# A change to a kernel

A Trainium2 kernel in raw Bass. Each change is traced through the code before it is run; then its result is given, and at the end why.

## The inputs

The reference program's inputs, by name, type and shape:

~~~text
x: float32 [4, 32, 128, 128]
L0_conv_filters: float32 [24, 2, 15, 15]
L0_conv_w1: float32 [32, 768]
L0_conv_b1: float32 [32]
L1_conv_weight: float32 [32, 32, 5, 5]
L2_conv_w1: float32 [32, 128]
L2_conv_b1: float32 [128]
L2_conv_w2: float32 [128, 288]
L2_conv_b2: float32 [288]
L3_conv_weights1: float32 [32, 32, 16, 16]
~~~

## The kernel

This version passes the check below. Parts that the changes do not touch are left out, as marked.

~~~python
import itertools
import math
from contextlib import ExitStack
import numpy as np
import concourse.bass as bass
from concourse import mybir
from concourse.alu_op_type import AluOpType as ALU
F32 = mybir.dt.float32
F16 = mybir.dt.float16
ACT = mybir.ActivationFunctionType
AX = mybir.AxisListType
ABSMAX = bass.bass_isa.ReduceOp.absmax
B, C, H, W = 4, 32, 128, 128
P = 128
HR, WR = H // 2, W // 2
NPIX = HR * WR
SO = 24
KF = 15
TINY = 1e-30
# ... lines 20 to 31 left out
CQ = C // 2
# ... lines 33 to 43 left out
CHUNK = 512
NCH = NPIX // CHUNK
K1 = 9
K2 = 4
TAPS = 9
TILES = 8
PR1, PC1 = HR + 3, WR + 4
FIRST_ROWS = 19
MODES = 16
TILES0 = 3
MARKS = 6
ORDER = (2, 0, 1)
AHEAD = 2 * MARKS
X_RE, X_IM, Y_RE, C_HALF, C_ALL, Y_IM = range(1, MARKS + 1)
PRODUCTS = ((0, 0), (0, 1), (1, 0))
# ... lines 59 to 62 left out
UNITS = 4
COPIES = 4
SEAM = 5
# ... lines 66 to 74 stand in the diff
            return stack.enter_context(nc.sbuf_tensor(name, shape, dt))
        def sem(name):
            return es.enter_context(nc.semaphore(name))
        X = sb("X", [P, B * NPIX])
# ... lines 79 to 91 left out
        rstd = sb("rstd", [P, B])
        shift = sb("shift", [P, B])
# ... lines 94 to 98 left out
        wmax = sb("wmax", [P, 2])
        w1max = sb("w1max", [P, CQ, UNITS])
        frec32 = sb("frec32", [P, 2, C])
# ... lines 102 to 110 stand in the diff
        sqr = sb("sqr", [P, TILES0, CHUNK], F32, s0)
        sqi = sb("sqi", [P, TILES0, CHUNK], F32, s0)
        mag = sb("mag", [P, TILES0, CHUNK], F32, s0)
        mhl = sb("mhl", [P, 2, 2, TILES0, CHUNK], F16, s0)
        patch = sb("patch", [P, 2, 3, TWIDE], F16, s0)
# ... lines 116 to 121 left out
        PH = sb("PH", [P, 2, 2, PR1, PC1], F16, s1)
# ... lines 123 to 131 left out
        W2 = sb("W2", [P, K2 * 4, C], F32, s2)
        W2h = sb("W2h", [P, B, K2, P], F16, s2)
        W2l = sb("W2l", [P, B, K2, P], F16, s2)
# ... lines 135 to 168 stand in the diff
        pw = es.enter_context(nc.psum_tensor("pw", [P, CHUNK], F32))
        w1s = wload[:, 0:CQ * UNITS * C].rearrange("p (q n) -> p q n", q=CQ)
        py16 = py[:, :, :].bitcast(F16)
        fws = sqr[:, :, :].rearrange("p t n -> p (t n)")[:, 0:2 * FSLOTS * C].rearrange("p (a g m) -> p a g m", a=2, m=C)
        re_bank = [pc[:, 0, :], pc[:, 1, :]]
        odd_bank = [pc[:, 2, :], pc[:, 3, :]]
        c_bank = [pn[:, :], pw[:, :]]
        n0 = CQ * UNITS * C
# ... lines 177 to 195 left out
        def cc(name):
            at, n = CONST_AT[name]
            return cst[:, at:at + n]
# ... lines 199 to 255 left out
        norm_ready = sem("norm_ready")
# ... lines 257 to 261 left out
        tile_out = sem("tile_out")
# ... lines 263 to 265 left out
        pool_ready = sem("pool_ready")
        hid_sum = sem("hid_sum")
# ... lines 268 to 288 stand in the diff
        v_chain = sem("v_chain")
        p_chain = sem("p_chain")
        INJOB = 4
        LASTJOB = INJOB + 2 * B
# ... lines 293 to 311 left out
        TILES_BEFORE = [TILES * k for k in range(2 * B + 1)]
        def reflect(engine, rows, link, top=True, bottom=True):
# ... lines 314 to 327 left out
        def _(sp):
# ... lines 329 to 450 left out
            for b in range(2, B):
                sp.wait_ge(x1_part, NCH * (b - 1))
                sp.dma_start(xin[b % 2], xn[:, b * NPIX:(b + 1) * NPIX]).then_inc(xn_in[b % 2], 16)
# ... lines 454 to 479 stand in the diff
        @block.gpsimd
        def _(gp):
            steps = [0]
            def link(ins):
                steps[0] += 1
                ins.then_inc(p_chain, 1)
                gp.wait_ge(p_chain, steps[0])
# ... lines 487 to 494 left out
            gp.wait_ge(fmax_ready, 1)
            nc.gpsimd.partition_all_reduce(fall[:, :], fmax[:, :], P, ABSMAX).then_inc(fall_ready, 1)
            gp.wait_ge(wmax_ready, 1)
            nc.gpsimd.partition_all_reduce(wall[:, 0:1], wmax[:, 0:1], P, ABSMAX).then_inc(wall_ready, 1)
            def rows(n, parts, i):
# ... lines 500 to 577 left out
            for b in range(2):
                gp.wait_ge(xn_in[b], 16 * NCH)
                for n in range(NCH):
                    gp.wait_ge(w1x_ready, (NG - 2) * CQ + b * NCH + n + 1)
                    xc = X[:, b * NPIX + n * CHUNK:b * NPIX + (n + 1) * CHUNK]
# ... lines 583 to 586 left out
            def low_part(k):
                layer, b = JOBS[k]
                s = k % 2
                if k > 0:
                    gp.wait_ge(hi_done, 2 * (k + 1))
                    nc.gpsimd.tensor_tensor(PH[:, s, 1, 1:1 + HR, 1:1 + WR],
                                            t32[:, :].rearrange("p (r w) -> p r w", w=WR),
                                            PH[:, s, 0, 1:1 + HR, 1:1 + WR], ALU.subtract).then_inc(lo_done, 1)
                rows = PH[:, s, :, :, :]
                if k == 0 or k >= B + 2:
                    return
                if layer == 2:
                    link(nc.gpsimd.memset(rows[:, :, 0:1, :], 0.0))
                    link(nc.gpsimd.memset(rows[:, :, 1 + HR:PR1, :], 0.0))
                    link(nc.gpsimd.memset(rows[:, :, :, 0:1], 0.0))
                    nc.gpsimd.memset(rows[:, :, :, 1 + WR:PC1], 0.0).then_inc(bordered, 1)
                    return
                gp.wait_ge(lo_done, k + 1)
                reflect(nc.gpsimd, rows, link).then_inc(bordered, 1)
# ... lines 606 to 612 stand in the diff
                act.wait_ge(var_ready, j + 1)
                nc.scalar.activation(std[:, 0:n], var[:, 0:n], ACT.Sqrt).then_inc(std_ready, 1)
            root(0, 1)
            act.wait_ge(norm_ready, 1)
            act.wait_ge(zeros_set, 2)
            raw = X[:, 0:BLOCK[0][1] * W].rearrange("p (r w t) -> p r w t", t=2, w=WR)
            nc.scalar.activation(area(0, 0, 0, WR), raw[:, :, :, 0], ACT.Identity, bias=shift[:, 0:1],
                                 scale=rstd[:, 0:1]).then_inc(first_hi, 1)
            act.wait_ge(first_diff, 1)
            nc.scalar.activation(area(1, 0, 0, DWID), diff, ACT.Identity, scale=rstd[:, 0:1]).then_inc(first_hi, 1)
            nc.scalar.activation(area(2, 0, 0, WR), diff1, ACT.Identity, scale=rstd[:, 0:1]).then_inc(first_hi, 1)
            act.wait_ge(wrec_ready, 1)
            for i, (to, w) in enumerate(zip(by_kind(w1hl[:, :, 0, :]), by_kind(w1s))):
                nc.scalar.activation(to, w, ACT.Identity, scale=w1col[:, i:i + 1]).then_inc(w1_hi, 1)
# ... lines 627 to 677 left out
            def high_part(k):
# ... lines 679 to 688 left out
                parts = ((0, FIRST_ROWS - 1, hi_first), (FIRST_ROWS - 1, HR, hi_done)) if k == 0 else ((0, HR, hi_done), )
                for r0, r1, signal in parts:
                    nc.scalar.activation(PH[:, k % 2, 0, 1 + r0:1 + r1, 1:1 + WR],
                                         xb[:, r0 * WR:r1 * WR].rearrange("p (r w) -> p r w", w=WR),
                                         ACT.Identity, bias=sh, scale=r).then_inc(signal, 1)
                if k:
                    nc.scalar.activation(t32[:, :], xb, ACT.Identity, bias=sh, scale=r).then_inc(hi_done, 1)
            high_part(0)
            root(INJOB, 1)
            act.wait_ge(norm_ready, INJOB + 1)
            for b in range(2, B):
                xb = X[:, b * NPIX:(b + 1) * NPIX]
                nc.scalar.activation(xb, xb, ACT.Identity, bias=shift[:, b:b + 1],
                                     scale=rstd[:, b:b + 1]).then_inc(in_done, 1)
            for k in range(1, 2 * B):
                high_part(k)
# ... lines 705 to 714 stand in the diff
            def link(ins):
                steps[0] += 1
                ins.then_inc(v_chain, 1)
                ve.wait_ge(v_chain, steps[0])
            def batch_stats(b, loaded=None):
                for i in range(NCH):
                    if loaded is not None and i % (NCH // 4) == 0:
                        ve.wait_ge(loaded[i // (NCH // 4)], 16)
# ... lines 723 to 733 left out
            def finish_norm(j, n, done=None, first=0):
                r, sh = rstd[:, first:first + n], shift[:, first:first + n]
                if 1 <= j <= 3:
                    ve.wait_ge(sums_in[j - 1], 32 if j == 3 else 16)
                    m = 4 if j == 2 else 8
                    to = red[:, 0:n, :].rearrange("p n s -> p (n s)")
                    link(nc.vector.tensor_reduce(to, gath[:, 0:2 * n * m].rearrange("p (m s) -> p s m", m=m),
                                                 AX.X, ALU.add))
                    link(nc.vector.tensor_scalar(to, to, 1.0 / m, None, ALU.mult))
                else:
                    ve.wait_ge(group_sums, j + 1)
                    link(nc.vector.tensor_copy(red[:, 0:n, :].rearrange("p n s -> p (n s)"), pn[:, 0:2 * n]))
                link(nc.vector.tensor_tensor(var[:, 0:n], red[:, 0:n, 0], red[:, 0:n, 0], ALU.mult))
                link(nc.vector.tensor_tensor(var[:, 0:n], red[:, 0:n, 1], var[:, 0:n], ALU.subtract))
                nc.vector.tensor_scalar(var[:, 0:n], var[:, 0:n], 0.0, EPS, ALU.max, ALU.add).then_inc(var_ready, 1)
                ve.wait_ge(std_ready, j + 1)
                link(nc.vector.reciprocal(r, std[:, 0:n]))
                ins = nc.vector.scalar_tensor_tensor(sh, red[:, 0:n, 0], -1.0, r, ALU.mult, ALU.mult)
                if done is None:
                    link(ins)
                else:
                    ins.then_inc(done, 1)
# ... lines 756 to 974 left out
                nc.vector.tensor_scalar(hid[:, :], pw[:, 8:9], cc("vb1"), 0.0, ALU.add, ALU.max).then_inc(hid_ready, 1)
            def filters(b):
                ve.wait_ge(k_sum, b + 1)
                link(nc.vector.tensor_tensor(k9[:, :], pw[:, 16:16 + TAPS], cc("vb2"), ALU.add))
# ... lines 979 to 991 left out
                flat = W2[:, :, :].rearrange("p n c -> p (n c)")
                fh = W2h[:, b, :, :].rearrange("p s m -> p (s m)")
                link(nc.vector.tensor_copy(fh, flat))
                nc.vector.tensor_tensor(W2l[:, b, :, :].rearrange("p s m -> p (s m)"), flat, fh,
                                        ALU.subtract).then_inc(filters_ready, 1)
            def evict(k, i0, i1):
                layer, b = JOBS[k]
                scale = lscale[:, 0:1] if layer == 1 else kscale[:, b:b + 1]
                for i in range(i0, i1):
                    ve.wait_ge(tile_done, TILES_BEFORE[k] + i + 1)
# ... lines 1002 to 1007 left out
                    for n, (acc, ps, to) in enumerate(todo):
                        ins = nc.vector.scalar_tensor_tensor(xb[to, :], acc[ps, :], scale[to, :], xb[to, :],
                                                             ALU.mult, ALU.add)
                        if n == len(todo) // 2 - 1:
                            link(ins)
# ... lines 1013 to 1018 stand in the diff
                layer, b = JOBS[k]
                at = b * NPIX + i * CHUNK
                ve.wait_ge(tile_out, FREE + TILES_BEFORE[k] + i + 1)
                ins = nc.vector.bn_stats(out_stats(b)[:, i, :] if layer == 1 else bst[:, i, :], X[:, at:at + CHUNK])
                if layer == 1:
                    ins.then_inc(x2_stat, 1)
                return ins
            for k in range(2 * B):
# ... lines 1027 to 1052 left out
                    filters(FILTER_IMAGE[k])
                last = tile_stats(k, NCH - 1)
                if JOBS[k][0] == 2:
# ... lines 1056 to 1154 stand in the diff
            nc.tensor.sem_inc(tile_out, FREE)
            nc.tensor.sem_inc(square_done, 2)
# ... lines 1157 to 1163 stand in the diff
                                       mom[:, 0:n, :].rearrange("p n s -> p (n s)"), start=True, stop=True)
                if pooled:
                    ins = nc.tensor.matmul(pn[:, 2:4], cc("channel"), mom[:, 0:1, :].rearrange("p n s -> p (n s)"),
                                           start=True, stop=True)
                ins.then_inc(group_sums, 1)
# ... lines 1169 to 1172 left out
                last = nc.tensor.matmul(pw[:, i:i + 1], frows[0:1, i, :], cc("one")[0:1, :], start=True, stop=True)
# ... lines 1174 to 1176 left out
            def zeros(to, start, stop):
                return nc.tensor.matmul(to, zero16[:, :], zero16[:, :].unsqueeze(1).broadcast_to([P, 4, P]),
                                        start=start, stop=stop)
# ... lines 1180 to 1344 left out
            for k in range(2 * B):
# ... lines 1346 to 1358 left out
                tiles(k, 5, 1)
                tiles(k, 6, 2)
# ... lines 1361 to 1419 stand in the diff
        at += n
    return where, at
CONST_AT, CONST_COLS = _const_columns()
def _shape_constants():
    p = np.arange(P)
    chan, ph = p % C, p // C
    parts = {}
# ... lines 1427 to 1438 left out
    for q in range(4):
        for s in range(K2):
            for a in range(2):
                for e in range(2):
                    dy = 2 * (s // 2) + q // 2 - (2 - a) + 1
                    dx = 2 * (s % 2) + q % 2 - (2 - e) + 1
# ... lines 1445 to 1467 stand in the diff
def _row_pairs(v):
    v = v.reshape(B, C, 2, YH, 2, W).transpose(1, 2, 4, 0, 3, 5)
    return np.ascontiguousarray(v).reshape(P, B * NPIX)
def _filters(f):
    out = np.zeros((P, 2, FSLOTS, 2, C), f.dtype)
# ... lines 1473 to 1478 left out
        for kt in range(2):
# ... lines 1480 to 1495 left out
    one = w.reshape(C, C, SO).transpose(1, 2, 0)
# ... lines 1497 to 1521 left out
def kernel(x, L0_conv_filters, L0_conv_w1, L0_conv_b1, L1_conv_weight, L2_conv_w1, L2_conv_b1, L2_conv_w2,
# ... lines 1523 to 1526 left out
    parts = _shape_constants()
    parts["b1"] = np.tile(np.asarray(L0_conv_b1), 4)[:, None]
    parts["vb1"] = np.asarray(L2_conv_b1)[:, None]
    parts["vb2"] = np.tile(np.asarray(L2_conv_b2).reshape(C, TAPS), (4, 1))
# ... lines 1531 to 1537 stand in the diff
        "xn": _phases(x),
        "fw": _filters(np.asarray(L0_conv_filters)),
        "w1": _mix(np.asarray(L0_conv_w1)),
        "lw": _blocks(np.asarray(L1_conv_weight)),
        "v1": np.ascontiguousarray(L2_conv_w1),
        "v2": np.ascontiguousarray(np.tile(np.asarray(L2_conv_w2).reshape(P, C, TAPS).transpose(0, 2, 1),
                                           (1, 1, 4))).reshape(P, TAPS * P),
# ... lines 1545 to 1559 stand in the diff
~~~

## The check

Each version is built for the chip and then run in the instruction-level simulator with its race detector on. The run must end, and the outputs must be finite and agree with the reference within bounds. A version can fail by a data race, a semaphore race, a deadlock, NaN or inf, wrong values, a read of memory that it has not written, or a refusal by the build. The simulator fills memory that was never written with NaN and refuses most reads of bytes that still belong to an earlier tile.

## Change 1, to the kernel above

~~~diff
--- before.py
+++ after.py
@@ -66,9 +66,12 @@
 CHUNKS = ((0, 4), (4, 8), (8, 16), (16, 24), (24, 32))
 FREE = 10
 TT = NPIX // P
-IBAS = 4
-INVERSE = [(b, n) for n0, n1 in ((0, IBAS), (IBAS, NCH)) for b in range(B) for n in range(n0, n1)]
-def build(nc, xt, xn, fw, w1, lw, v1, v2, w3, w3n, const, basis, ibasis, out):
+WIDE = 3 * 4 * CHUNK
+GROUPS = NCH
+ACT_TILES = (0, 1, 3)
+BLOCKS = 4
+INVERSE = [(2 * p + b, 2 * g + c) for p in range(2) for g in range(BLOCKS) for c in range(2) for b in range(2)]
+def build(nc, xt, xn, fw, w1, lw, v1, v2, w3, w3n, const, trig, rows_f, rows_i, out):
     es = ExitStack()
     with es:
         def sb(name, shape, dt=F32, stack=es):
@@ -102,9 +105,13 @@
         w1col = sb("w1col", [P, 2])
         wall = sb("wall", [P, 2])
         wrec = sb("wrec", [P, 2])
-        wload = sb("wload", [P, (IBAS - 1) * 4 * CHUNK])
+        wload = sb("wload", [P, WIDE])
         HL = sb("HL", [P, TILES0 * AREA * ROW + 16], F16)
         mv3 = sb("mv3", [P, B, 2])
+        w3max = sb("w3max", [P, 5])
+        w3all = sb("w3all", [P, 1])
+        w3rec = sb("w3rec", [P, 1])
+        oscale = sb("oscale", [P, 1])
         zero16 = sb("zero16", [P, P], F16)
         s0 = ExitStack()
         HL1 = sb("HL1", [P, TILES0 * AREA1 * ROW + 16], F16, s0)
@@ -135,34 +142,32 @@
         s2.close()
         s1.close()
         s3 = ExitStack()
+        rowi = sb("rowi", [P, BLOCKS, 2, 8, 2, P], F16, s3)
         G = sb("G", [P, 2, B * C], F32, s3)
         XX = sb("XX", [P, 2, B, 2, C], F32, s3)
-        WW = sb("WW", [P, 2, C, 2, C], F32, s3)
         R = sb("R", [P, 2, B, C], F32, s3)
-        LL = sb("LL", [P, 2, 2, 4, C], F32, s3)
-        LLhl = sb("LLhl", [P, B, 2, 4, 4 * C], F16, s3)
-        w3max = sb("w3max", [P, 1], F32, s3)
-        w3all = sb("w3all", [P, 1], F32, s3)
-        w3rec = sb("w3rec", [P, 1], F32, s3)
-        oscale = sb("oscale", [P, 1], F32, s3)
-        ident16 = sb("ident16", [P, P], F16, s3)
+        RH = sb("RH", [P, 2, 2, B * C], F16, s3)
         s4 = ExitStack()
-        WL = sb("WL", [P, 2, 2, C * C], F32, s4)
-        xg = sb("xg", [P, 2, B, P], F32, s4)
-        xhl = sb("xhl", [P, 2, 2, B * P], F16, s4)
+        xg = sb("xg", [P, B, CHUNK], F32, s4)
+        xhl = sb("xhl", [P, 2, 2, B, CHUNK], F16, s4)
         xT = sb("xT", [P, 2, 2 * B * P], F16, s4)
+        Z = sb("Z", [P, 2, 2, CHUNK], F16, s4)
         s4.close()
-        prod = sb("prod", [P, 2, C, 2 * C], F32, s3)
+        prod = sb("prod", [P, 2, 2, C, 2 * C], F32, s3)
+        V = sb("V", [P, BLOCKS, 2, CHUNK], F16, s3)
         s3.close()
         def by_kind(v):
             n = v.shape[2] // UNITS
             return [v[:, :, u0 * n:u1 * n] for u0, u1 in ((0, 2), (2, 4))]
         hl_flat = HL[:, :].bitcast(F32)
         xin = [hl_flat[:, 0:NPIX], wload[:, 0:NPIX]]
-        ibas = [v.bitcast(F16).rearrange("p (h m n) -> p h m n", h=2, m=4)
-                for v in [hl_flat[:, 0:4 * CHUNK]]
-                + [wload[:, i * 4 * CHUNK:(i + 1) * 4 * CHUNK] for i in range(IBAS - 1)]]
-        bas = hl_flat[:, 4 * CHUNK:8 * CHUNK].bitcast(F16).rearrange("p (s h n) -> p s h n", s=4, h=2)
+        WL = wload[:, 0:4 * C * C].rearrange("p (k t n) -> p k t n", k=2, t=2)
+        rowf = wload[:, 4 * C * C:WIDE].bitcast(F16).rearrange("p (s t h m) -> p s t h m", s=2, t=4, h=2)
+        WW = hl_flat[:, 0:4 * C * C].rearrange("p (k o t i) -> p k o t i", k=2, o=C, t=2)
+        trig_at = HL[:, 8 * C * C:8 * C * C + 256 + 4 * 256 + P]
+        colf = trig_at[:, 0:256].rearrange("p (r e h n) -> p r e h n", r=2, e=2, h=2)
+        coli = trig_at[:, 256:1280].rearrange("p (e h n) -> p e h n", e=2, h=2)
+        ident16 = trig_at[:, 1280:1280 + P]
         pc = es.enter_context(nc.psum_tensor("pc", [P, 4, CHUNK], F32))
         py = es.enter_context(nc.psum_tensor("py", [P, 2, CHUNK], F32))
         pn = es.enter_context(nc.psum_tensor("pn", [P, CHUNK], F32))
@@ -268,21 +273,31 @@
         hid_ready = sem("hid_ready")
         k_sum = sem("k_sum")
         w3_in = sem("w3_in")
-        bas_in = [sem(f"bas_in{i}") for i in range(4)]
-        ibas_in = [sem(f"ibas_in{i}") for i in range(IBAS)]
+        trig_in = sem("trig_in")
+        rowf_in = [sem(f"rowf_in{i}") for i in range(2)]
+        rowi_in = [sem(f"rowi_in{i}") for i in range(BLOCKS)]
         w3max_ready = sem("w3max_ready")
         w3all_ready = sem("w3all_ready")
-        ident_ready = sem("ident_ready")
-        xg_norm = sem("xg_norm")
+        ww_ready = sem("ww_ready")
         xg_hi = sem("xg_hi")
         xg_ready = sem("xg_ready")
         xT_done = sem("xT_done")
-        xT_out = sem("xT_out")
-        spec_tile = sem("spec_tile")
-        spec_done = sem("spec_done")
+        xT_act = sem("xT_act")
+        xT_dve = sem("xT_dve")
+        col_tile = sem("col_tile")
+        z_hi = sem("z_hi")
+        z_lo = sem("z_lo")
+        row_group = sem("row_group")
         G_ready = sem("G_ready")
         Gn_ready = sem("Gn_ready")
-        LL_ready = sem("LL_ready")
+        XX_ready = sem("XX_ready")
+        XX_copied = sem("XX_copied")
+        prod_ready = sem("prod_ready")
+        reduced = sem("reduced")
+        R_ready = sem("R_ready")
+        v_done = sem("v_done")
+        v_hi = sem("v_hi")
+        v_lo = sem("v_lo")
         inv_done = sem("inv_done")
         inv_out = sem("inv_out")
         saved = sem("saved")
@@ -454,26 +469,23 @@
             sp.wait_ge(y_out, NG + 1)
             sp.dma_start(v1s[:, :], v1).then_inc(v_in, 16)
             sp.dma_start(v2s[:, :, :].rearrange("p t m -> p (t m)"), v2).then_inc(v_in, 16)
+            def row_table(q):
+                sp.dma_start(rowf[:, q % 2, :, :, :].rearrange("p t h m -> p (t h m)"), rows_f[q]).then_inc(rowf_in[q % 2], 16)
             sp.wait_ge(x1_done, 2)
-            for s in range(4):
-                sp.dma_start(bas[:, s, :, :].rearrange("p h n -> p (h n)"), basis[s]).then_inc(bas_in[s], 16)
-            for s in range(IBAS):
-                sp.dma_start(ibas[s].rearrange("p h m n -> p (h m n)"), ibasis[s]).then_inc(ibas_in[s], 16)
-            sp.wait_ge(tile_out, FREE + TILES_BEFORE[2 * B])
             for kt in range(2):
                 sp.dma_start(WL[:, kt, 0, :], w3[kt]).then_inc(w3_in, 16)
                 sp.dma_start(WL[:, kt, 1, :], w3n[kt]).then_inc(w3_in, 16)
-            with sp.Fori(1, TT // 4) as t4:
-                for s in range(4):
-                    sp.wait_ge(spec_tile, 4 * t4 + (s - 3))
-                    sp.dma_start(bas[:, s, :, :].rearrange("p h n -> p (h n)"),
-                                 basis[bass.ds(4 * t4 + s, 1)].rearrange("o p n -> (o p) n")
-                                 ).then_inc(bas_in[s], 16)
+            sp.dma_start(trig_at, trig).then_inc(trig_in, 16)
+            row_table(0)
+            row_table(1)
+            sp.wait_ge(tile_out, FREE + TILES_BEFORE[2 * B])
+            for g in range(BLOCKS):
+                sp.dma_start(rowi[:, g, :, :, :, :].rearrange("p k n h m -> p (k n h m)"), rows_i[g]).then_inc(rowi_in[g], 16)
+            for q in range(2, GROUPS):
+                sp.wait_ge(row_group, q - 1)
+                row_table(q)
             for i, (b, n) in enumerate(INVERSE):
                 sp.wait_ge(inv_out, i + 1)
-                if b == B - 1 and n + IBAS < NCH:
-                    sp.dma_start(ibas[n].rearrange("p h m n -> p (h m n)"), ibasis[n + IBAS]
-                                 ).then_inc(ibas_in[n], 16)
                 cols = slice(b * NPIX + n * CHUNK, b * NPIX + (n + 1) * CHUNK)
                 sp.dma_start(out[:, cols], X[:, cols]).then_inc(saved, 16)
             sp.wait_ge(saved, 16 * len(INVERSE))
@@ -606,7 +618,22 @@
             for k in range(2 * B):
                 low_part(k)
             gp.wait_ge(w3max_ready, 1)
-            nc.gpsimd.partition_all_reduce(w3all[:, :], w3max[:, :], P, ABSMAX).then_inc(w3all_ready, 1)
+            nc.gpsimd.partition_all_reduce(w3all[:, :], w3max[:, 4:5], P, ABSMAX).then_inc(w3all_ready, 1)
+            for kt in range(2):
+                a = WL[:, kt, 0, :].rearrange("p (o i) -> p o i", i=C)
+                n = WL[:, kt, 1, :].rearrange("p (o i) -> p o i", i=C)
+                nc.gpsimd.tensor_tensor(WW[:, kt, :, 0, :], a, n, ALU.add).then_inc(ww_ready, 1)
+                nc.gpsimd.tensor_tensor(WW[:, kt, :, 1, :], a, n, ALU.subtract).then_inc(ww_ready, 1)
+            gp.wait_ge(ww_ready, 4)
+            gp.wait_ge(XX_copied, 1)
+            for b in range(1, B):
+                if b >= 2:
+                    gp.wait_ge(reduced, 2 * (b - 1))
+                for kt in range(2):
+                    nc.gpsimd.tensor_tensor(
+                        prod[:, b % 2, kt, :, :], WW[:, kt, :, :, :].rearrange("p o t i -> p o (t i)"),
+                        XX[:, kt, b, :, :].rearrange("p t i -> p (t i)").unsqueeze(1).broadcast_to([P, C, 2 * C]),
+                        ALU.mult).then_inc(prod_ready, 1)
         @block.scalar
         def _(act):
             def root(j, n):
@@ -705,10 +732,42 @@
                 if 2 <= k < B + 2:
                     root(job(k + 2), 1)
             root(LASTJOB, B)
-            with act.Fori(0, TT // 2) as t2:
-                for s in range(2):
-                    act.wait_ge(xT_done, 2 * t2 + (s + 1 + 2))
-                    nc.scalar.activation(xT[:, s, :], py16[:, s, :], ACT.Identity).then_inc(xT_out, 1)
+            act.wait_ge(norm_ready, LASTJOB + 1)
+            def high_chunk(q, b):
+                if b == 0 and q >= 2:
+                    act.wait_ge(xT_done, 4 * (q - 1))
+                nc.scalar.activation(xhl[:, q % 2, 0, b, :], X[:, b * NPIX + q * CHUNK:b * NPIX + (q + 1) * CHUNK],
+                                     ACT.Identity, bias=shift[:, b:b + 1], scale=rstd[:, b:b + 1]).then_inc(xg_hi, 1)
+            def columns_high(q):
+                act.wait_ge(col_tile, 4 * (q + 1))
+                if q >= 2:
+                    act.wait_ge(row_group, q - 1)
+                nc.scalar.activation(Z[:, q % 2, 0, :], pc[:, q % 4, :], ACT.Identity).then_inc(z_hi, 1)
+            for b in range(B):
+                high_chunk(0, b)
+            for q in range(GROUPS):
+                for n, tt in enumerate(ACT_TILES):
+                    t = 4 * q + tt
+                    act.wait_ge(xT_done, t + 1)
+                    if t >= 2:
+                        act.wait_ge(col_tile, t - 1)
+                    nc.scalar.activation(xT[:, t % 2, :], py16[:, t % 2, :], ACT.Identity).then_inc(xT_act, 1)
+                    if n == 0 and q >= 1:
+                        columns_high(q - 1)
+                    if q + 1 < GROUPS:
+                        high_chunk(q + 1, n)
+                if q + 1 < GROUPS:
+                    high_chunk(q + 1, B - 1)
+            columns_high(GROUPS - 1)
+            act.wait_ge(XX_ready, 4)
+            nc.scalar.activation(XX[:, :, :, :, :].rearrange("p k b t c -> p (k b t c)"), pn[:, :],
+                                 ACT.Identity).then_inc(XX_copied, 1)
+            for p in range(2):
+                for g in range(BLOCKS):
+                    act.wait_ge(v_done, 4 * p + g + 1)
+                    if p == 1:
+                        act.wait_ge(inv_done, 4 * (g + 1))
+                    nc.scalar.activation(V[:, g, 0, :], py[:, g % 2, :], ACT.Identity).then_inc(v_hi, 1)
         @block.vector
         def _(ve):
             steps = [0]
@@ -1013,6 +1072,15 @@
                     ins.then_inc(tile_out, 1)
                     if i > 0:
                         tile_stats(k, i - 1)
+                    if k == 2 * B - 2 and i % 2 == 1:
+                        weight_max(i // 2)
+            def weight_max(i):
+                if i == 0:
+                    ve.wait_ge(w3_in, 64)
+                link(nc.vector.tensor_reduce(w3max[:, i:i + 1], WL[:, i // 2, i % 2, :], AX.X, ALU.max,
+                                             apply_absolute_value=True))
+                if i == 3:
+                    nc.vector.tensor_reduce(w3max[:, 4:5], w3max[:, 0:4], AX.X, ALU.max).then_inc(w3max_ready, 1)
             def out_stats(b):
                 return bstx[:, b * NCH:(b + 1) * NCH, :] if b < B - 1 else bst[:, NCH:2 * NCH, :]
             def tile_stats(k, i):
@@ -1056,99 +1124,94 @@
                     link(last)
                     link(nc.vector.bn_aggr(mv3[:, JOBS[k][1], :], bst[:, 0:NCH, :].rearrange("p n s -> p (n s)")))
             moments_of(mv3, B)
-            finish_norm(LASTJOB, B)
-            nc.vector.tensor_copy(ident16[:, :], cc("ident")).then_inc(ident_ready, 1)
-            for part, (t0, t1) in enumerate([(0, 4), (4, 8), (8, 11), (11, TT // 2)]):
-                with ve.Fori(t0, t1) as t2:
-                    for s in range(2):
-                        ve.wait_ge(xT_done, 2 * t2 + (s + 1))
-                        for b in range(B):
-                            last = nc.vector.tensor_scalar(
-                                xg[:, s, b, :], X[:, bass.ds(t2 * (2 * P) + (b * NPIX + s * P), P)],
-                                rstd[:, b:b + 1], shift[:, b:b + 1], ALU.mult, ALU.add)
-                        last.then_inc(xg_norm, 1)
-                        ve.wait_ge(xg_norm, 2 * t2 + (s + 1))
-                        tile = xg[:, s, :, :].rearrange("p b n -> p (b n)")
-                        nc.vector.tensor_copy(xhl[:, s, 0, :], tile).then_inc(xg_hi, 1)
-                        ve.wait_ge(xg_hi, 2 * t2 + (s + 1))
-                        nc.vector.tensor_tensor(xhl[:, s, 1, :], tile, xhl[:, s, 0, :],
-                                                ALU.subtract).then_inc(xg_ready, 1)
-                if part == 0:
-                    ve.wait_ge(w3_in, 64)
-                    nc.vector.tensor_reduce(w3max[:, :], WL[:, :, :, :].rearrange("p k t n -> p (k t n)"), AX.X,
-                                            ALU.max, apply_absolute_value=True).then_inc(w3max_ready, 1)
-                elif part == 1:
-                    ve.wait_ge(w3all_ready, 1)
-                    link(nc.vector.tensor_scalar(w3all[:, :], w3all[:, :], TINY, None, ALU.max))
-                    nc.vector.tensor_scalar(oscale[:, :], w3all[:, :], 1.0 / H, None, ALU.mult)
-                    link(nc.vector.reciprocal(w3rec[:, :], w3all[:, :]))
-                    link(nc.vector.tensor_scalar(w3rec[:, :], w3rec[:, :], 0.5, None, ALU.mult))
-                if part >= 2:
-                    kt = part - 2
-                    a = WL[:, kt, 0, :].rearrange("p (o i) -> p o i", i=C)
-                    n = WL[:, kt, 1, :].rearrange("p (o i) -> p o i", i=C)
-                    nc.vector.tensor_tensor(WW[:, kt, :, 0, :], a, n, ALU.add)
-                    link(nc.vector.tensor_tensor(WW[:, kt, :, 1, :], a, n, ALU.subtract))
-            ve.wait_ge(spec_done, 1)
-            cosw = cc("cosw").rearrange("p (k g) -> p k g", k=2)
-            sinw = cc("sinw").rearrange("p (k g) -> p k g", k=2)
-            for sgn in range(2):
-                tab = sinw if sgn else cosw
-                for g in range(4):
-                    for kt in range(2):
-                        gk = G[:, kt, :].rearrange("p (b c) -> p b c", b=B)
-                        acc = pc[:, 2 * sgn + kt, :].rearrange("p (b g c) -> p b g c", b=B, g=4)
-                        if sgn == 0 and g == 0:
-                            ins = nc.vector.tensor_scalar(gk, acc[:, :, g, :], tab[:, kt, g:g + 1], None, ALU.mult)
-                        else:
-                            ins = nc.vector.scalar_tensor_tensor(gk, acc[:, :, g, :], tab[:, kt, g:g + 1], gk,
-                                                                 ALU.mult, ALU.add)
-                        if sgn == 1 and g == 3:
-                            ins.then_inc(G_ready, 1)
-                    if not (sgn == 1 and g == 3):
-                        link(ins)
+            finish_norm(LASTJOB, B, norm_ready)
+            ve.wait_ge(norm_ready, LASTJOB + 1)
+            def low_chunks(q, b0):
+                for b in range(b0, b0 + 2):
+                    last = nc.vector.tensor_scalar(
+                        xg[:, b, :], X[:, b * NPIX + q * CHUNK:b * NPIX + (q + 1) * CHUNK],
+                        rstd[:, b:b + 1], shift[:, b:b + 1], ALU.mult, ALU.add)
+                link(last)
+                for b in range(b0, b0 + 2):
+                    ve.wait_ge(xg_hi, 4 * q + b + 1)
+                    nc.vector.tensor_tensor(xhl[:, q % 2, 1, b, :], xg[:, b, :], xhl[:, q % 2, 0, b, :],
+                                            ALU.subtract).then_inc(xg_ready, 1)
+            def columns_low(q):
+                ve.wait_ge(z_hi, q + 1)
+                nc.vector.tensor_tensor(Z[:, q % 2, 1, :], pc[:, q % 4, :], Z[:, q % 2, 0, :],
+                                        ALU.subtract).then_inc(z_lo, 1)
+            low_chunks(0, 0)
+            low_chunks(0, 2)
+            for q in range(GROUPS):
+                if q + 1 < GROUPS:
+                    low_chunks(q + 1, 0)
+                if q >= 1:
+                    columns_low(q - 1)
+                t = 4 * q + 2
+                ve.wait_ge(xT_done, t + 1)
+                ve.wait_ge(col_tile, t - 1)
+                nc.vector.tensor_copy(xT[:, t % 2, :], py16[:, t % 2, :]).then_inc(xT_dve, 1)
+                if q + 1 < GROUPS:
+                    low_chunks(q + 1, 2)
+            columns_low(GROUPS - 1)
+            ve.wait_ge(w3all_ready, 1)
+            link(nc.vector.tensor_scalar(w3all[:, :], w3all[:, :], TINY, None, ALU.max))
+            nc.vector.tensor_scalar(oscale[:, :], w3all[:, :], 1.0 / H, None, ALU.mult)
+            link(nc.vector.reciprocal(w3rec[:, :], w3all[:, :]))
+            link(nc.vector.tensor_scalar(w3rec[:, :], w3rec[:, :], 0.5, None, ALU.mult))
+            ve.wait_ge(row_group, GROUPS)
+            for kt, acc in enumerate((pn, pw)):
+                nc.vector.tensor_scalar(G[:, kt, :], acc[:, 0:P], 1.0 / H, None, ALU.mult).then_inc(G_ready, 1)
             ve.wait_ge(G_ready, 2)
             ve.wait_ge(Gn_ready, 1)
+            xx = pn[:, :].rearrange("p (k b t c) -> p k b t c", k=2, b=B, t=2)
             for kt in range(2):
-                nc.vector.tensor_scalar(XX[:, kt, :, 0, :], G[:, kt, :].rearrange("p (b c) -> p b c", b=B),
-                                        w3rec[:, 0:1], None, ALU.mult)
-                last = nc.vector.tensor_scalar(XX[:, kt, :, 1, :],
-                                               pn[:, kt * P:(kt + 1) * P].rearrange("p (b c) -> p b c", b=B),
-                                               w3rec[:, 0:1], None, ALU.mult)
+                nc.vector.tensor_scalar(xx[:, kt, :, 0, :], G[:, kt, :].rearrange("p (b c) -> p b c", b=B),
+                                        w3rec[:, 0:1], None, ALU.mult).then_inc(XX_ready, 1)
+                nc.vector.tensor_scalar(xx[:, kt, :, 1, :],
+                                        py[:, 0, kt * P:(kt + 1) * P].rearrange("p (b c) -> p b c", b=B),
+                                        w3rec[:, 0:1], None, ALU.mult).then_inc(XX_ready, 1)
+            ve.wait_ge(XX_ready, 4)
+            ve.wait_ge(ww_ready, 4)
+            def reduce_modes(b, kt):
+                if b >= 1:
+                    ve.wait_ge(prod_ready, 2 * (b - 1) + kt + 1)
+                nc.vector.tensor_reduce(R[:, kt, b, :], prod[:, b % 2, kt, :, :], AX.X, ALU.add).then_inc(reduced, 1)
+                if kt == 0:
+                    return
+                ve.wait_ge(reduced, 2 * (b + 1))
+                link(nc.vector.tensor_copy(RH[:, :, 0, b * C:(b + 1) * C], R[:, :, b, :]))
+                nc.vector.tensor_tensor(RH[:, :, 1, b * C:(b + 1) * C], R[:, :, b, :], RH[:, :, 0, b * C:(b + 1) * C],
+                                        ALU.subtract).then_inc(R_ready, 1)
+            def rows_low(p, g):
+                ve.wait_ge(v_hi, 4 * p + g + 1)
+                nc.vector.tensor_tensor(V[:, g, 1, :], py[:, g % 2, :], V[:, g, 0, :], ALU.subtract).then_inc(v_lo, 1)
+            def add(i0):
+                for i in range(i0, i0 + 4):
+                    b, n = INVERSE[i]
+                    ve.wait_ge(inv_done, i + 1)
+                    xc = X[:, b * NPIX + n * CHUNK:b * NPIX + (n + 1) * CHUNK]
+                    nc.vector.scalar_tensor_tensor(xc, pc[:, i % 4, :], oscale[:, 0:1], xc,
+                                                   ALU.mult, ALU.add).then_inc(inv_out, 1)
+            for kt in range(2):
+                last = nc.vector.tensor_tensor(
+                    prod[:, 0, kt, :, :], WW[:, kt, :, :, :].rearrange("p o t i -> p o (t i)"),
+                    xx[:, kt, 0, :, :].rearrange("p t i -> p (t i)").unsqueeze(1).broadcast_to([P, C, 2 * C]),
+                    ALU.mult)
             link(last)
-            def mix_modes(b):
+            for b in range(2):
                 for kt in range(2):
-                    last = nc.vector.tensor_tensor(
-                        prod[:, kt, :, :], WW[:, kt, :, :, :].rearrange("p o t i -> p o (t i)"),
-                        XX[:, kt, b, :, :].rearrange("p t i -> p (t i)").unsqueeze(1).broadcast_to([P, C, 2 * C]),
-                        ALU.mult)
-                link(last)
-                link(nc.vector.tensor_reduce(R[:, :, b, :], prod[:, :, :, :], AX.X, ALU.add))
-                for sgn in range(2):
-                    tab = cc("sin" if sgn else "cos").rearrange("p (k g) -> p k g", k=2)
-                    for kt in range(2):
-                        last = nc.vector.tensor_tensor(
-                            LL[:, sgn, kt, :, :], R[:, kt, b, :].unsqueeze(1).broadcast_to([P, 4, C]),
-                            tab[:, kt, :].unsqueeze(2).broadcast_to([P, 4, C]), ALU.mult)
-                link(last)
-                flat = LL[:, :, :, :, :].rearrange("p s k g o -> p (s k g o)")
-                parts = LLhl[:, b, :, :, :].rearrange("p h m n -> p h (m n)")
-                link(nc.vector.tensor_copy(parts[:, 0, :], flat))
-                ins = nc.vector.tensor_tensor(parts[:, 1, :], flat, parts[:, 0, :], ALU.subtract)
-                ins.then_inc(LL_ready, 1)
-            def add(i):
-                b, n = INVERSE[i]
-                ve.wait_ge(inv_done, i + 1)
-                xc = X[:, b * NPIX + n * CHUNK:b * NPIX + (n + 1) * CHUNK]
-                nc.vector.scalar_tensor_tensor(xc, pc[:, i % 4, :], oscale[:, 0:1], xc,
-                                               ALU.mult, ALU.add).then_inc(inv_out, 1)
-            mix_modes(0)
-            for b in range(1, B):
-                mix_modes(b)
-                for i in range((b - 1) * IBAS, b * IBAS):
-                    add(i)
-            for i in range((B - 1) * IBAS, len(INVERSE)):
-                add(i)
+                    reduce_modes(b, kt)
+            for p in range(2):
+                rows_low(p, 0)
+                rows_low(p, 1)
+                for g in range(BLOCKS):
+                    add(16 * p + 4 * g)
+                    if g + 2 < BLOCKS:
+                        rows_low(p, g + 2)
+                    if p == 0 and g < 3:
+                        for b, kt in (((2, 0), (2, 1)), ((3, 0), ), ((3, 1), ))[g]:
+                            reduce_modes(b, kt)
         @block.tensor
         def _(pe):
             nc.tensor.sem_inc(conv_done, AHEAD)
@@ -1157,7 +1220,6 @@
             nc.tensor.sem_inc(c_read, 1)
             nc.tensor.sem_inc(y_zero, CQ // 2)
             nc.tensor.sem_inc(y_out, 1)
-            nc.tensor.sem_inc(xT_done, 2)
             def stats(j, n, pooled=False):
                 pe.wait_ge(moments, j + 1)
                 ins = nc.tensor.matmul(pn[:, 0:2 * n], cc("rows" if j == 0 else "channel" if j == INJOB else "group"),
@@ -1361,59 +1423,97 @@
                 if FILTER_IMAGE[k] is not None:
                     taps_sum(FILTER_IMAGE[k])
             stats(LASTJOB, B)
-            pe.wait_ge(tile_out, FREE + TILES_BEFORE[2 * B])
-            for m in range(4):
-                zeros(pc[:, m, :], True, False)
-            def transposes(t, s):
-                pe.wait_ge(xg_ready, t + 1)
+            pe.wait_ge(trig_in, 16)
+            def transposes(t):
+                pe.wait_ge(xg_ready, 4 * (t // 4 + 1))
+                if t >= 2:
+                    column_data(t - 2)
+                pixels = slice(t % 4 * P, (t % 4 + 1) * P)
                 for i in range(2 * B):
-                    last = nc.tensor.transpose(py16[:, s % 2, i * P:(i + 1) * P],
-                                               xhl[:, s % 2, i // B, i % B * P:(i % B + 1) * P], ident16[:, :])
+                    last = nc.tensor.transpose(py16[:, t % 2, i * P:(i + 1) * P],
+                                               xhl[:, t // 4 % 2, i // B, i % B, pixels], ident16)
                 last.then_inc(xT_done, 1)
-            def spectrum(t, s, t4):
-                pe.wait_ge(xT_out, t + 1)
-                pe.wait_ge(bas_in[s], t4 * 16 + 16)
-                for m in range(4):
-                    for wt, h in ((0, 0), (0, 1), (1, 0)):
-                        last = nc.tensor.matmul(pc[:, m, :], bas[:, s, wt, m * P:(m + 1) * P],
-                                                xT[:, s % 2, h * B * P:(h + 1) * B * P], start=False, stop=False)
-                last.then_inc(spec_tile, 1)
-            pe.wait_ge(ident_ready, 1)
-            transposes(0, 0)
-            with pe.Fori(0, TT // 4 - 1) as t4:
-                for s in range(4):
-                    transposes(t4 * 4 + (s + 1), (s + 1) % 4)
-                    spectrum(t4 * 4 + s, s, t4)
-            t4 = TT // 4 - 1
-            for s in range(4):
-                if s < 3:
-                    transposes(t4 * 4 + s + 1, s + 1)
-                spectrum(t4 * 4 + s, s, t4)
-            for m in range(4):
-                last = zeros(pc[:, m, :], False, True)
-            last.then_inc(spec_done, 1)
+            def column_data(t):
+                q, tt = t // 4, t % 4
+                if tt in ACT_TILES:
+                    pe.wait_ge(xT_act, 3 * q + ACT_TILES.index(tt) + 1)
+                else:
+                    pe.wait_ge(xT_dve, q + 1)
+            def column_transform(t):
+                q = t // 4
+                column_data(t)
+                if t % 4 == 0 and q >= 4:
+                    pe.wait_ge(z_lo, q - 3)
+                data = xT[:, t % 2, :].rearrange("p (h b g c) -> p h b g c", h=2, b=B, g=4)
+                for e in range(2):
+                    for wt, h in PRODUCTS:
+                        for j in range(4):
+                            last = nc.tensor.matmul(pc[32 * j:32 * j + 32, q % 4, t % 4 * P:(t % 4 + 1) * P],
+                                                    colf[:, j // 2, e, wt, :], data[:, h, :, 2 * (j % 2) + e, :],
+                                                    start=e == wt == h == 0, stop=e == wt == 1)
+                last.then_inc(col_tile, 1)
+            def row_transform(q):
+                pe.wait_ge(z_lo, q + 1)
+                pe.wait_ge(rowf_in[q % 2], 16 * (q // 2 + 1))
+                for tt in range(4):
+                    for kt, acc in enumerate((pn, pw)):
+                        for wt, h in PRODUCTS:
+                            last = nc.tensor.matmul(acc[:, 0:P], rowf[:, q % 2, tt, wt, kt * P:(kt + 1) * P],
+                                                    Z[:, q % 2, h, tt * P:(tt + 1) * P],
+                                                    start=q == tt == wt == h == 0,
+                                                    stop=q == GROUPS - 1 and tt == 3 and wt == 1)
+                last.then_inc(row_group, 1)
+            transposes(0)
+            for t in range(TT):
+                if t + 1 < TT:
+                    transposes(t + 1)
+                column_transform(t)
+                if t % 4 == 3 and t > 3:
+                    row_transform(t // 4 - 1)
+            row_transform(GROUPS - 1)
             pe.wait_ge(G_ready, 2)
             perm = cc("mirror").rearrange("p (i o m) -> p i o m", i=2, o=2)
             for o in range(2):
                 for i in range(2):
-                    last = nc.tensor.matmul(pn[:, o * P:(o + 1) * P], perm[:, i, o, :], G[:, i, :],
+                    last = nc.tensor.matmul(py[:, 0, o * P:(o + 1) * P], perm[:, i, o, :], G[:, i, :],
                                             start=(i == 0), stop=(i == 1))
             last.then_inc(Gn_ready, 1)
-            for i, (b, n) in enumerate(INVERSE):
-                pe.wait_ge(LL_ready, b + 1)
-                pe.wait_ge(ibas_in[n % IBAS], 16 * (n // IBAS + 1))
-                if i >= 4:
-                    pe.wait_ge(inv_out, i - 3)
-                mm = 0
-                for m in range(4):
-                    for wt, h in ((0, 0), (0, 1), (1, 0)):
-                        last = nc.tensor.matmul(pc[:, i % 4, :], LLhl[:, b, wt, m, :], ibas[n % IBAS][:, h, m, :],
-                                                start=(mm == 0), stop=(mm == 11))
-                        mm += 1
-                last.then_inc(inv_done, 1)
+            def rows_inverse(p, g):
+                pe.wait_ge(R_ready, 2 * p + 2)
+                pe.wait_ge(rowi_in[g], 16)
+                if 4 * p + g >= 2:
+                    pe.wait_ge(v_lo, 4 * p + g - 1)
+                for n in range(8):
+                    for kt in range(2):
+                        for wt, h in PRODUCTS:
+                            last = nc.tensor.matmul(py[:, g % 2, n * 2 * C:(n + 1) * 2 * C], rowi[:, g, kt, n, wt, :],
+                                                    RH[:, kt, h, p * 2 * C:(p + 1) * 2 * C],
+                                                    start=kt == wt == h == 0, stop=kt == wt == 1)
+                last.then_inc(v_done, 1)
+            def columns_inverse(p, g):
+                pe.wait_ge(v_lo, 4 * p + g + 1)
+                rows = V[:, g, :, :].rearrange("p h (r a b o) -> p h r a b o", r=4, a=2, b=2)
+                for i in range(16 * p + 4 * g, 16 * p + 4 * g + 4):
+                    b, n = INVERSE[i]
+                    if i >= 4:
+                        pe.wait_ge(inv_out, i - 3)
+                    for half in range(2):
+                        for wt, h in PRODUCTS:
+                            for ae in range(4):
+                                last = nc.tensor.matmul(pc[32 * ae:32 * ae + 32, i % 4, half * 256:(half + 1) * 256],
+                                                        rows[:, wt, 2 * (n % 2) + half, ae // 2, b % 2, :],
+                                                        coli[:, ae % 2, h, :], start=wt == h == 0, stop=wt == 1)
+                    last.then_inc(inv_done, 1)
+            for p in range(2):
+                rows_inverse(p, 0)
+                rows_inverse(p, 1)
+                for g in range(BLOCKS):
+                    columns_inverse(p, g)
+                    if g + 2 < BLOCKS:
+                        rows_inverse(p, g + 2)
 def _const_columns():
     widths = [("rows", P), ("group", P), ("channel", P), ("ident", P), ("mirror", 4 * P), ("taps", TAPS * 4 * K2), ("chan", C),
-              ("cosw", 8), ("sinw", 8), ("cos", 8), ("sin", 8), ("one", 1), ("b1", 1), ("vb1", 1), ("vb2", TAPS)]
+              ("one", 1), ("b1", 1), ("vb1", 1), ("vb2", TAPS)]
     at, where = 0, {}
     for name, n in widths:
         where[name] = (at, n)
@@ -1445,23 +1545,36 @@
                     if 0 <= dy < 3 and 0 <= dx < 3:
                         taps[ph == q, 3 * dy + dx, s, a, e] = 1.0
     parts["taps"] = taps.reshape(P, -1)
-    k1, k2 = (m // MODES).reshape(2, P), (m % MODES).reshape(2, P)
-    for name, f in (("cos", np.cos), ("sin", np.sin)):
-        table = [[f(2 * math.pi * (k1[kt] * (g // 2) + k2[kt] * (g % 2)) / H) for g in range(4)] for kt in range(2)]
-        parts[name] = np.array(table).transpose(2, 0, 1).reshape(P, 8)
-        parts[name + "w"] = parts[name] / H
     return parts
-def _bases():
+def _halves(v):
+    high = v.astype(np.float16)
+    return np.stack([high, (v - high).astype(np.float16)])
+def _trig():
+    k2, w = np.arange(MODES), np.arange(WR)
+    angle = [2 * math.pi * k2[:, None] * (2 * w[None, :] + e) / H for e in range(2)]
+    cas = np.stack([np.stack([np.cos(a) + np.sin(a), np.cos(a) - np.sin(a)]) for a in angle]).reshape(2, 2 * MODES, WR)
+    colf = np.zeros((2, WR, 2, 2, 2 * MODES))
+    coli = np.zeros((4, 2 * MODES, 2, 4, WR))
+    for r in range(2):
+        colf[r, :, r] = cas.transpose(2, 0, 1)
+    for r in range(4):
+        coli[r, :, :, r] = cas.transpose(1, 0, 2)
+    colf = _halves(colf.reshape(P, 2, 2, 2 * MODES)).transpose(1, 2, 3, 0, 4).reshape(P, -1)
+    coli = _halves(coli.reshape(P, 2, 4 * WR)).transpose(1, 2, 0, 3).reshape(P, -1)
+    return np.ascontiguousarray(np.concatenate([colf, coli, np.eye(P, dtype=np.float16)], 1))
+def _row_tables():
     m = np.arange(MODES * MODES)
-    pos = np.arange(NPIX)
-    turns = (m[:, None] // MODES * (pos[None, :] // WR) + m[:, None] % MODES * (pos[None, :] % WR)) % HR
-    angle = 2 * math.pi * turns / HR
-    cas = np.stack([np.cos(angle) + np.sin(angle), np.cos(angle) - np.sin(angle)]).reshape(4, P, NPIX)
-    high = cas.astype(np.float16)
-    parts = np.stack([high, (cas - high).astype(np.float16)])
-    basis = parts.reshape(2, 4 * P, TT, P).transpose(2, 3, 0, 1).reshape(TT, P, 2 * 4 * P)
-    ibasis = parts.reshape(2, 4, P, NCH, CHUNK).transpose(3, 2, 0, 1, 4).reshape(NCH, P, 2 * 4 * CHUNK)
-    return np.ascontiguousarray(basis), np.ascontiguousarray(ibasis)
+    k1, k2 = m // MODES, m % MODES
+    def table(y):
+        angle = 2 * math.pi * k1[None, :] * y[:, None] / H
+        same = (np.arange(MODES)[:, None] == k2[None, :]) * 1.0
+        wave = np.stack([np.cos(angle), np.sin(angle)], 1)
+        return (wave[:, :, None, :] * same[None, None, :, :]).reshape(P, MODES * MODES)
+    forward = _halves(np.stack([table(4 * t + np.arange(4)) for t in range(TT)]))
+    rows_f = forward.reshape(2, GROUPS, 4, P, 2 * P).transpose(1, 3, 2, 0, 4).reshape(GROUPS, P, -1)
+    inverse = _halves(np.stack([table(8 * (n // 2) + 2 * np.arange(4) + n % 2) for n in range(8 * BLOCKS)]))
+    rows_i = inverse.reshape(2, BLOCKS, 8, P, 2, P).transpose(1, 5, 4, 2, 0, 3).reshape(BLOCKS, P, -1)
+    return np.ascontiguousarray(rows_f), np.ascontiguousarray(rows_i)
 def _phases(v):
     v = v.reshape(B, C, HR, 2, WR, 2).transpose(3, 5, 1, 0, 2, 4)
     return np.ascontiguousarray(v).reshape(P, B * NPIX)
@@ -1531,7 +1644,7 @@
     const = np.zeros((P, CONST_COLS), np.float32)
     for name, (at, n) in CONST_AT.items():
         const[:, at:at + n] = parts[name]
-    basis, ibasis = _bases()
+    rows_f, rows_i = _row_tables()
     w3, w3n = _modes(np.asarray(L3_conv_weights1))
     arrays = {
         "xt": _row_pairs(x.transpose(0, 1, 3, 2)),
@@ -1545,15 +1658,16 @@
         "w3": w3,
         "w3n": w3n,
         "const": const,
-        "basis": basis,
-        "ibasis": ibasis,
+        "trig": _trig(),
+        "rows_f": rows_f,
+        "rows_i": rows_i,
     }
     nc = bacc.Bacc("TRN2", target_bir_lowering=False, num_devices=1)
     t = {n: nc.dram_tensor(n, a.shape, F16 if a.dtype == np.float16 else F32, kind="ExternalInput").ap()
          for n, a in arrays.items()}
     out = nc.dram_tensor("out", (P, B * NPIX), F32, kind="ExternalOutput").ap()
     build(nc, t["xt"], t["xn"], t["fw"], t["w1"], t["lw"], t["v1"], t["v2"], t["w3"], t["w3n"],
-          t["const"], t["basis"], t["ibasis"], out)
+          t["const"], t["trig"], t["rows_f"], t["rows_i"], out)
     r = run_bass_kernel_spmd(nc, [arrays], core_ids=[0])
     got = r.results[0]["out"].reshape(2, 2, C, B, HR, WR).transpose(3, 2, 4, 0, 5, 1)
     return np.ascontiguousarray(got).reshape(B, C, H, W)
~~~

### Trace

1. Hunks in order.
- Constants: `IBAS` goes; `WIDE` = 6144, `GROUPS` = 8, `BLOCKS` = 4; `INVERSE` has 32 entries ordered p, g, c, b.
- Buffers: `wload` stays 6144 columns; `w3max` gets 5 columns; `rowi`, `RH`, `Z`, `V` are new; `prod` doubles. `WL` and `rowf` move into `wload`, `WW` and `trig_at` into `HL`.
- Semaphores: new sets for tables, columns, rows, `XX`, `prod`, `V`.
- SP: w3, trig and row tables, `rowi`, output stores.
- GpSimd: `WW`, and `prod` for b = 1..3.
- ScalarE: `xhl` high, `xT`, `Z` high, the `XX` copy, `V` high.
- VectorE: `weight_max`, low halves, `G`, `xx` in bank `pn`, reductions, adds.
- TensorE: transposes, column and row transforms, inverse; the two `xT_done` credits go.
- Host: `_trig`, `_row_tables`, arguments.

2. Do the views fit? `WL` takes 4*32*32 = 4096 columns; `rowf` takes 2048 fp32 = 4096 F16 = 2*4*2*256. `WW` takes 8192 F16 of `HL`; `trig_at` takes 256 + 1024 + 128 = 1408 after it. `HL` must hold 9600, but AREA and ROW are left out. In s3 the fixed part is 32768+1024+2048+1024+1024 = 37888 bytes; the larger inner part is `prod` 32768 + `V` 8192. The full SBUF total cannot be formed from printed lines.

3. Are the reused bytes free? SP issues w3, trig and the first two row tables after `sp.wait_ge(x1_done, 2)`, the gate that covered the old tables in `wload` and the front of `HL`. The earlier readers beyond column 8192 of `HL` are unprinted. GpSimd writes `WW` after `w3max_ready`, which follows VectorE's `w3_in` 64; that DMA itself followed `x1_done`. `rowi` waits for all `tile_out`, so the convolutions have finished with PH and W2h/W2l. The storage of `bst` is unprinted.

4. `weight_max` runs at k = 6, i = 1, 3, 5, 7, giving indices 0..3. Each partial maximum is linked; the last signals. The four w3 DMAs share one semaphore, but only the full 64 is awaited, so no partial count is used.

5. Could dropping `nc.tensor.sem_inc(xT_done, 2)` strand a wait? ScalarE now waits `t + 1`, the count after transpose t. For t = 0, `xg_ready` reaches 4 from `low_chunks(0, 0)` and `(0, 2)`. `transposes(2)` calls `column_data(0)`, so bank 0 of `py` has been read. `xT` slot t%2 waits `col_tile` t-1, which means column t-2 is finished. The credits have no remaining consumer.

6. First trips: ScalarE makes chunks (1,0) and (1,1) before its tt = 3 wait for `xT_done` 4. VectorE's `low_chunks(1, 0)` needs only `xg_hi` 6, then copies t = 2; TensorE can do transposes 3 and column 2. ScalarE next makes (1,2), (1,3), VectorE reaches `xg_ready` 8, and `transposes(4)` starts. No cycle there.

7. Middle and end: `high_chunk(2,0)` waits `xT_done` 4, so slot 0 of `xhl` is free. Column group 4 waits `z_lo` 1 before reusing `pc` bank 0. `columns_high(7)` needs `row_group` 6, reached by `row_transform(5)` at t = 27. `row_table(2)` waits `row_group` 1. `xg` rewrites are separated from earlier reads by a later linked VectorE instruction.

8. `finish_norm(LASTJOB, B, norm_ready)` is awaited at 13. `INJOB + 1` already awaits 5 after job 4, consistent with one increment per job; some callers are unprinted.

9. PSUM starts. Column matmuls write 32 partitions at 32j, so groups interleaved over j lie in different quadrants; the Trainium skill's PSUM page says `first_mm` clears by bank × quadrant. Column ranges for successive tt run one after another, so clearing bits does not disturb finished data. `pn` and `pw` start only at q = tt = wt = h = 0 and accumulate alone. Inverse halves finish before the next start.

10. Values. cas(a+b) = cos a·cas b + sin a·cas(-b); `cas` holds cos+sin and cos-sin, `wave` holds cos and sin. Rows 4t + (0..3) match j = (r, a). Inverse n = 2r + a matches the view of `V`, and chunk 2g + c uses rows 2c and 2c+1. The scale 1/H in `G` and 1/H in `oscale` keep the old product. No finite-value fault appears.

11. Bank `pn` after the row transforms: VectorE reads it into `G`, waits `G_ready` 2, then writes `xx` over all 512 columns with four `XX_ready` increments. What reads it next? ScalarE: `act.wait_ge(XX_ready, 4)` then `nc.scalar.activation(XX[...], pn[:, :], ...)`. VectorE: `ve.wait_ge(XX_ready, 4)`, `ve.wait_ge(ww_ready, 4)`, then `prod[:, 0, kt, :, :]` from `xx[:, kt, 0, :, :]`, which is the same bank and the same partitions.

12. Does `ww_ready` order them? GpSimd raises it after `w3all_ready`, with no dependence on `XX_copied`; `gp.wait_ge(XX_copied, 1)` comes later and guards only GpSimd. VectorE never waits `XX_copied`. So both engines are released by the same count 4 and read `pn` with no order. No byte is changed, but the Trainium skill's PSUM page says ScalarE-read with VectorE-read on one bank × quadrant raises a collision, and colliding reads return wrong data. The passing text pairs two engines on a bank through a data dependency, as `z_hi` does between the `Z` halves; here no such dependency exists.

13. Remaining reuse: GpSimd writes `prod[:, 0]` for b = 2 after `reduced` 2, and b = 3 after 4. `R_ready` 4 arrives from the reductions placed in g = 0..2, before `rows_inverse(1, 0)` needs it. `py` banks alternate under `v_lo`; ScalarE's second-pass `V` waits `inv_done` 4(g+1); `pc` reuse waits `inv_out` i-3. Output stores wait per tile. These close.

14. Weighing: semaphores, shapes and mathematics hold in the printed lines; SBUF space and the size of `HL` stay unseen. The one unordered pair is ScalarE and VectorE on bank `pn` after `XX_ready` 4, which is released together on ordinary schedules. The forecast is a PSUM bank conflict there; the main doubt is whether two reads count for the detector.

Verdict before the run: it fails with a data race (chance of passing: 43 in 100).

### Result

The version failed with a data race.

~~~text
PsumBankConflict: PSUM bank conflict (core 0): DVE READ(pn) and the earlier Activation READ(pn) both use PSUM bank 6, partitions 0-31, and nothing orders them: the earlier instruction is Activation instruction #2933 and engine DVE is only synchronized with Activation instructions through #2932.
Prior Instruction I-4144 : ACT Activation wait:S[XX_ready]>=4 out=[dt.float32@XX_set:[[512, 128], [1, 512]]] in=[dt.float32@pn_set:[[512, 128], [1, 512]], 0, 1, 0] func=ActivationFunctionType.Identity  update:S[XX_copied]++1
Current Instruction I-6884 : DVE TensorTensor wait:S[ww_ready]>=4 out=[dt.float32@prod_set:[[8192, 128], [1, 2048]]] in=[dt.float32@HL_set:[[5312, 128], [1, 2048]], dt.float32@pn_set:[[512, 128], [0, 32], [1, 64]]] op=AluOpType.mult 
~~~

## Trying a fix

Steps 11 and 12 found it: Activation #2933 is the `XX` copy from `pn`, and DVE's `prod` multiply reads bank 6 knowing Activation only through #2932. The multiply must wait for `XX_copied`; that keeps both reads and leaves GpSimd's use of `XX` unchanged.

~~~diff
--- before.py
+++ after.py
@@ -1174,4 +1174,5 @@
             ve.wait_ge(XX_ready, 4)
             ve.wait_ge(ww_ready, 4)
+            ve.wait_ge(XX_copied, 1)
             def reduce_modes(b, kt):
                 if b >= 1:
~~~

`XX_copied` rises when ScalarE's copy completes, so both VectorE multiplies now follow its read of `pn`. The copy needs only four `XX_ready` increments, all issued before the new wait, so no cycle arises. The `Z` and `V` pairs already have `z_hi` and `v_hi`. No buffer or count changes. The remaining risk is a later fault hidden in the inverse part or wrong values; the printed reuse counts there close. Chance of passing: 88 in 100.

The patched version passed the check.

The pass confirms that waiting on `XX_copied` ends the conflict and that no other fault the check can see was hidden behind it; the patched version was not run on a chip. The wait cures the fault without surplus order: it gives up just the overlap of ScalarE's copy with VectorE's first products, which was the conflict itself. The `pn` operand and all the rest of the change stay.

## Why change 1 failed

The deciding rule goes by bank and quadrant, not by bytes: two engines may not access one bank and quadrant without an order between them, reads included. The PSUM page of the Trainium skill states it. Before the change no such pair stood here: VectorE alone read the mirrored result from `pn`.

A chip would likely be harmed: that page measured ScalarE-read with VectorE-read as raising the collision error, with mostly wrong data where they overlap. This kernel on a chip: not run.

The trace in hindsight. The forecast before the run was right, and steps 11 and 12 decided it. The pass of the patched version, which differs by one wait, bears them out.

One phrase in step 12 is false. "The passing text pairs two engines on a bank ... as `z_hi` does": `z_hi` and `Z` are in lines the change adds. That does not alter the finding.

The result settles step 14's doubt, since two reads count. The message's 5312-column `HL` holds 10624 F16, above the 9600 that step 2 left open. Steps 3 and 8 rested partly on left-out lines.

To carry over. When a change lets two different engines access one PSUM bank and quadrant, check that semaphore waits order the two accesses, directly or through a chain. A shared producer count releases both engines and orders neither, and read against read still conflicts.
